# A change to a kernel

A Trainium2 kernel in raw Bass. Each change is traced through the code before it is run; then its result is given, and at the end why.

## The inputs

From the reference program:

~~~python
kernel_name = 'mk_decoder_postln_d2_seqx_r8_79bf08'
~~~

The reference program's inputs, by name, type and shape:

~~~text
x: float32 [16, 128, 256]
ctx_2048: float32 [16, 128, 256]
fside_S2_0: float32 [128]
L0_attn_w_attn: float32 [768, 256]
L0_attn_b_attn: float32 [768]
L0_attn_w_proj: float32 [256, 256]
L0_attn_b_proj: float32 [256]
L0_xattn_ssm_kernel: float32 [16, 256]
L0_xattn_D: float32 [16]
L0_ffn_W_g: float32 [1024, 256]
L0_ffn_W_u: float32 [1024, 256]
L0_ffn_W_d: float32 [256, 1024]
L1_attn_W_in: float32 [256, 1288]
L1_attn_conv_w: float32 [4, 768]
L1_attn_conv_b: float32 [768]
L1_attn_dt_bias: float32 [8]
L1_attn_A_log: float32 [8]
L1_attn_D: float32 [8]
L1_attn_norm_scale: float32 [512]
L1_attn_W_out: float32 [512, 256]
L1_xattn_k: float32 [16, 256]
L1_ffn_w_gate: float32 [1024, 256]
L1_ffn_w_up: float32 [1024, 256]
L1_ffn_w_down: float32 [256, 1024]
~~~

## The kernel

This version passes the check below. Parts that the changes do not touch are left out, as marked.

~~~python
from collections import namedtuple
from contextlib import ExitStack
import numpy as np
import concourse.bass as bass
from concourse import mybir
F32 = mybir.dt.float32
BF16 = mybir.dt.bfloat16
ALU = mybir.AluOpType
ACT = mybir.ActivationFunctionType
AX = mybir.AxisListType
P = 128
B, S, D = 16, 128, 256
# ... lines 13 to 15 left out
HM, J = 16, 8
# ... lines 17 to 19 left out
def upto(eng, sem, value):
    if not (isinstance(value, int) and value <= 0):
        eng.wait_ge(sem, value)
# ... lines 23 to 26 left out
def interleave(first, n_first, second, n_second, start):
    for i in range(max(n_first, start + n_second)):
        if i < n_first:
# ... lines 30 to 40 stand in the diff
        self.whole = ExitStack()
        self.scope = self.whole
        self.side = "left"
# ... lines 44 to 55 left out
def attention(ch, T, d, s):
# ... lines 57 to 66 left out
    mask = ch.sb("at_mask", [P, 2, S], BF16)
# ... lines 68 to 93 left out
    def sync(sp):
# ... lines 95 to 109 left out
        for dst, src in ((T["wgu0_low"], d["wgu0"][:, 0, :]), (T["wgu0_high"], d["wgu0"][:, 1, :].rearrange("p (a w) -> p a w", a=2)),
                         (T["wd0"][:, :, :], d["wd0"]), (T["toep"][:, :, :], d["toep0"]), (T["CTXT"][:, :, :], d["ctxT"]),
                         (T["mixD"][:, :], d["mixD"].partition_broadcast(P)), (T["tri"][:, :], d["tri"])):
            sp.dma_start(dst, src).then_inc(s["later_in"], 16)
        sp.wait_ge(s["later_in"], 112)
    def tensor(pe):
# ... lines 116 to 217 left out
        def x_turn(n):
# ... lines 219 to 250 left out
    def scalar(act):
        act.wait_ge(s["value_in"], 48)
        nc.scalar.copy(identb[:, :], ident[:, :])
        nc.scalar.copy(mask[:, :, :], maskf[:, :, :]).then_inc(s["consts"], 1)
        def keep_p(n, t):
# ... lines 256 to 284 left out
        def keep_x(n):
            if not 0 <= n < B:
                return
            act.wait_ge(s["x_made"], n + 1)
            nc.scalar.copy(XT[:, :, tok(n)], b1[:, 0:D].rearrange("p (c s) -> p c s", c=C)).then_inc(s["x_kept"], 1)
# ... lines 290 to 301 left out
    def vector(dve):
# ... lines 303 to 328 left out
        def sums(n):
            if not 0 <= n < B:
                return
            dve.wait_ge(s["back_made"], n + 1)
            nc.vector.reciprocal(RC[n % 2][:, :], b2[:, :].rearrange("p (h e) -> p h e", h=H0)[:, :, HD0]).then_inc(s["sum_inv"], 1)
# ... lines 334 to 340 left out
        def residual(n):
            if not 0 <= n < B:
                return
            dve.wait_ge(s["proj_made"], n + 1)
            dve.wait_ge(s["res_ready"], n + 1)
            nc.vector.tensor_tensor(Y[n % 3][:, :], b0[:, 0:D], XR[n % 2][:, :], ALU.add).then_inc(s["proj_kept"], 1)
        def stats(n):
            if not 0 <= n < B:
                return
            dve.wait_ge(s["proj_kept"], n + 1)
            nc.vector.bn_stats(ST[n % 2][:, :], Y[n % 3][:, :]).then_inc(s["stats1"], 1)
        def aggregate(n):
            if not 0 <= n < B:
                return
            held(dve, s["stats1"], n + 1, T["dve_passed"])
            nc.vector.bn_aggr(MV[n % 3][:, :], ST[n % 2][:, :]).then_inc(s["stats2"], 1)
        def norm_x(n):
            if not 0 <= n < B:
                return
            norm(dve, nc, Y[n % 3], X[:, n, :], MV[n % 3], RS[n % 2], s["rstd"], s["ln_done"], n)
# ... lines 361 to 380 left out
    def gpsimd(pool):
# ... lines 382 to 392 left out
        def residual(n):
# ... lines 394 to 400 left out
        def rstd(n):
            if not 0 <= n < B:
                return
            inv_std(pool, nc, T, MV[n % 3], VE[n % 2], RS[n % 2], T["eps5"], s["stats2"], s["eps_added"], s["rstd"], n)
        def step(i):
# ... lines 406 to 412 left out
            if i == 8:
                pool.wait_ge(s["later_in"], 112)
# ... lines 415 to 422 left out
def inv_std(pool, nc, T, mv, ve, rs, eps, stats, eps_added, rstd, b):
    pool.wait_ge(stats, b + 1)
    nc.gpsimd.tensor_tensor(ve[:, :], mv[:, 1:2], eps[:, :], ALU.add).then_inc(eps_added, 1)
    pool.wait_ge(eps_added, b + 1)
    nc.gpsimd.tensor_tensor(rs[:, :], ve[:, :], T["mhalf"][:, :], ALU.pow).then_inc(rstd, 1)
def norm(dve, nc, y, xn, mv, rs, rstd, ln_done, b):
    dve.wait_ge(rstd, b + 1)
    nc.vector.tensor_scalar(xn, y[:, :], mv[:, 0:1], rs[:, :], ALU.subtract, ALU.mult).then_inc(ln_done, 1)
HB, NI = B // 2, 2 * HM
def mixer(ch, T, d, s, before, name, toep, skip, banks):
# ... lines 433 to 439 left out
    def head(t):
        return t[:, :, :].rearrange("p c (b h j) -> p c h b j", b=B, h=HM)
    def sync(sp):
        if skip:
            sp.wait_ge(before["x_kept"], B)
            sp.wait_ge(before["diag_made"], HM)
# ... lines 446 to 448 left out
        else:
            sp.wait_ge(before["y1_made"], B)
# ... lines 451 to 477 left out
    def gpsimd(pool):
        def step(n):
            h, a = divmod(n, HM)
            if skip and n == 12:
                pool.wait_ge(before["x_kept"], B)
# ... lines 483 to 485 left out
            if not skip and a == 0:
                pool.wait_ge(before["x_kept"], HB * (h + 1))
# ... lines 488 to 494 left out
    def tensor(pe):
        def step(n):
            a = n % HM
            if skip and n == 0:
                pe.wait_ge(before["shifted"], 4 * B)
            if skip and n == 2:
                pe.wait_ge(before["back_kept"], B)
                pe.wait_ge(before["ct_kept"], B)
            if not skip and n == 0:
                pe.wait_ge(before["tapped"], CC * NG)
                pe.wait_ge(before["sz_made"], 4 * NG)
            if not skip and n == 1:
                pe.wait_ge(before["xs_kept"], B)
            if not skip and n == 2:
                pe.wait_ge(before["cbm_made"], B)
                pe.wait_ge(before["y1_made"], B)
# ... lines 511 to 516 left out
            if skip and n == 24:
# ... lines 518 to 521 left out
    def vector(dve):
        def times_q(n):
            h, a = divmod(n, HM)
            if skip and a == 0:
                dve.wait_ge(before["x_kept"], HB * (h + 1))
            dve.wait_ge(s["conved"], n + 1)
            upto(dve, s["reduced"], n - 1)
            for c in range(C):
                q = head(qt)[:, c, a, bass.ts(h, HB), :].unsqueeze(2).broadcast_to([P, HB, J, J])
                nc.vector.tensor_tensor(PR[n % 2][:, c, :, :].rearrange("p (b j) i -> p b j i", b=HB),
                                        bY[n % 3][c][:, :].rearrange("p (b j i) -> p b j i", b=HB, j=J), q, ALU.mult).then_inc(s["multed"], 1)
        def add_up(n):
            h, a = divmod(n, HM)
            dve.wait_ge(s["multed"], 2 * n + 2)
            if skip and n == HM:
                dve.wait_ge(s["signed"], 1)
            if not skip and n == 0:
                dve.wait_ge(before["y_made"], B)
                dve.wait_ge(before["args_made"], B)
            nc.vector.tensor_reduce(head(MIX)[:, :, a, bass.ts(h, HB), :], PR[n % 2][:, :, :, :].rearrange("p c (b j) i -> p c b j i", b=HB),
                                    op=ALU.add, axis=AX.X).then_inc(s["reduced"], 1)
        def step(n):
            times_q(n)
            if n:
                add_up(n - 1)
            if skip and n == 25:
                dve.wait_ge(s["totalled"], 1)
                nc.vector.tensor_scalar(T["wscale"][:, :], banks[0][:, 0:3], 1.0 / (FF * D), 1e-5, ALU.mult, ALU.max).then_inc(s["scales"], 1)
                dve.wait_ge(s["scales"], 1)
# ... lines 551 to 557 stand in the diff
        self.eng, self.sem, self.n = eng, sem, n
    def start(self, item):
        self.item, self.j = item, 0
    def __call__(self, instruction, wait=True):
# ... lines 562 to 565 left out
def ffn0(ch, T, d, s):
# ... lines 567 to 572 left out
    ST, MV, VE, RS = two("st", [P, 6]), two("mv", [P, 2]), two("ve", [P, 1]), two("rs", [P, 1])
# ... lines 574 to 580 left out
    def sync(sp):
# ... lines 582 to 585 left out
        for dst, src in later:
            sp.dma_start(dst, src).then_inc(s["later_in"], 16)
        sp.wait_ge(s["later_in"], 16 * len(later))
    def tensor(pe):
        def mix_turn(n):
            if not 0 <= n < B:
                return
            upto(pe, s["summed"], n)
            upto(pe, s["x_kept"], n - 9)
# ... lines 595 to 609 left out
        def gate(n, k):
# ... lines 611 to 613 left out
            upto(pe, s[f"silu{k}_made"], n)
# ... lines 615 to 623 left out
        def p_turn(n, k):
# ... lines 625 to 633 left out
        def down(n, k):
# ... lines 635 to 643 left out
        def x_turn(n):
# ... lines 645 to 647 left out
            pe.wait_ge(s["summed"], min(n + 10, B))
            upto(pe, s["x_kept"], n)
# ... lines 650 to 652 left out
        def step(i):
            mix_turn(i)
            gate(i - 3, 1)
            p_turn(i - 4, 0)
            p_turn(i - 4, 1)
            up(i - 3, 1)
            up(i - 3, 0)
            gate(i - 3, 0)
            x_turn(i - 9)
# ... lines 662 to 668 stand in the diff
                return
            act.wait_ge(s["q_turned"], n + 1)
            upto(act, s["u0_made"], n - 1)
            upto(act, s["g0_made"], n - 1)
            nc.scalar.copy(QT[n % 2][:, :, :], bQT[:, 0:D].rearrange("p (c s) -> p c s", c=C)).then_inc(s["q_kept"], 1)
        def silu(n, k):
            if not 0 <= n < B:
                return
            act.wait_ge(s[f"g{k}_made"], n + 1)
            act.wait_ge(s["inv_made"], n + 1)
            upto(act, s[f"p{k}_made"], n - 1)
            nc.scalar.activation(SL[n % 2][:, bass.ts(k, 512)], bG[k][:, :], ACT.Silu, scale=INV[n % 4][:, :]).then_inc(s[f"silu{k}_made"], 1)
        def keep_p(n, k):
# ... lines 682 to 686 left out
        def keep_x(n):
            if not 0 <= n < B:
                return
            act.wait_ge(s["x_turned"], n + 1)
            nc.scalar.copy(XT[:, :, tok(n)], b5[:, 0:D].rearrange("p (c s) -> p c s", c=C)).then_inc(s["x_kept"], 1)
        def step(i):
            keep_q(i)
            keep_p(i - 1, 0)
            keep_p(i - 1, 1)
# ... lines 696 to 702 stand in the diff
                return
            dve.wait_ge(s["mix_turned"], n + 1)
            nc.vector.tensor_tensor(Y[n % 2][:, :], b5[:, 0:D], X[:, n, :], ALU.add).then_inc(s["summed"], 1)
        def stats(n):
            if not 0 <= n < B:
                return
            dve.wait_ge(s["summed"], n + 1)
            nc.vector.bn_stats(ST[n % 2][:, :], Y[n % 2][:, :]).then_inc(s["stats1"], 1)
        def aggregate(n):
            if not 0 <= n < B:
                return
            upto(dve, s["va"], n - 1)
            held(dve, s["stats1"], n + 1, T["dve_passed"])
            nc.vector.bn_aggr(MV[n % 2][:, :], ST[n % 2][:, :]).then_inc(s["stats2"], 1)
        def norm_x(n):
            if not 0 <= n < B:
                return
            norm(dve, nc, Y[n % 2], X[:, n, :], MV[n % 2], RS[n % 2], s["rstd"], s["normed"], n)
# ... lines 721 to 744 left out
        def multiply(n, k):
            if not 0 <= n < B:
                return
            dve.wait_ge(s[f"silu{k}_made"], n + 1)
# ... lines 749 to 752 left out
        def add_down(n):
# ... lines 754 to 757 left out
        def stats3(n):
# ... lines 759 to 763 left out
            nc.vector.bn_aggr(MV3[n % 2][:, :], ST3[n % 2][:, :]).then_inc(s["stats3"], 1)
        def norm_out(n):
# ... lines 766 to 768 left out
        def step(i):
            add_x(i)
            quantise(i - 2)
            norm_out(i - 5)
            multiply(i - 3, 0)
            multiply(i - 3, 1)
            stats(i)
            norm_x(i - 1)
            peak(i - 1)
            add_down(i - 4)
            step_size(i - 1)
# ... lines 780 to 786 stand in the diff
                return
            inv_std(pool, nc, T, MV[n % 2], VE[n % 2], RS[n % 2], T["eps5"], s["stats2"], s["eps_added"], s["rstd"], n)
        def rstd3(n):
            if not 0 <= n < B:
                return
            inv_std(pool, nc, T, MV3[n % 2], VE3[n % 2], RS3[n % 2], T["eps5"], s["stats3"], s["eps_added3"], s["rstd3"], n)
        def rms(n):
# ... lines 794 to 796 left out
            pool.wait_ge(s["rstd"], n + 1)
# ... lines 798 to 811 left out
        def step(i):
            rstd(i)
            rms(i)
            rstd3(i - 3)
            step_back(i)
        return step
    return Stage(sync, tensor, scalar, vector, gpsimd)
NH, HP = 8, 64
DI = NH * HP
CC = (DI + 2 * P) // P
def late_tiles(ch, T):
    for n, shape in (("win", [P, C, DI + CC * P]), ("wout", [P, 4, D]), ("ns", [P, 4]), ("cw", [P, CC, 4]), ("cb", [P, CC]), ("dcol", [P, 4]),
# ... lines 824 to 838 left out
GB = 2
GS_ = GB * S
NG = B // GB
UNITS = [("x", r) for r in range(CC)] + [("z", r) for r in range(4)]
NU = len(UNITS)
def state_space(ch, T, d, s, before):
# ... lines 845 to 853 left out
    XC, SZ = two("xc", [P, CC, GS_]), two("sz", [P, 4, GS_])
# ... lines 855 to 857 left out
    Y, ST, MV, VE, RS = two("y", [P, D]), two("st", [P, 6]), two("mv", [P, 2]), two("ve", [P, 1]), two("rs", [P, 1])
    bT, bCB, bX0, bX1, bX2, bY, bXT, bO = T["banks"]
    bX = [bX0, bX1, bX2]
    row_in = [ch.sem(f"ss_row_in{k}") for k in range(2)]
    X, XT, DT, CUM, ident, tri, win, wout, cw, cb, dcol = (T[n] for n in ("X", "XT", "DT", "CUM", "ident", "tri", "win", "wout", "cw", "cb", "dcol"))
    ea = ch.sb("dt_ea", [P, NH])
    dtf = ch.sb("dt_f", [P, 512])
    du, de, dt_, dr, dz, dz2, dp, dm, da = (ch.sb(f"dt_{n}", [P, B, NH]) for n in "u e t r z z2 p m a".split())
    cumt = ch.sb("dt_cumt", [P, S])
    dt_made, dt_kept, dt_turned, dt_exped, math, pre, cum_made, cum_kept, cum_out, wout_made = (
        ch.sem(f"dt_{n}") for n in "made kept turned exped math pre cum_made cum_kept cum_out wout_made".split())
    def sync(sp):
        sp.wait_ge(cum_kept, 1)
        sp.dma_start(T["cum_rows"], cumt[:, :]).then_inc(cum_out, 16)
        sp.wait_ge(cum_out, 16)
        for a in range(B):
            upto(sp, s["args_made"], a - 1)
# ... lines 875 to 886 stand in the diff
            mm.then_inc(dt_turned, 1)
        def unit(g, n):
            if not 0 <= g < NG:
                return
            kind, r = UNITS[n]
            if n == 0:
                pe.wait_ge(before["x_kept"], GB * (g + 1))
            if g == 0 and n == 0:
                pe.wait_ge(before["later_in"], 160)
            if g == 0 and n < 3:
                pe.wait_ge(before[("silu1_made", "p1_made", "p0_made")[n]], B)
            back = NU * g + n - len(bX)
            if back >= 0:
                if UNITS[back % NU][0] == "x":
                    pe.wait_ge(s["tapped"], CC * (back // NU) + back % NU + 1)
                else:
                    pe.wait_ge(s["sz_made"], 4 * (back // NU) + back % NU - CC + 1)
            off = DI + P * r if kind == "x" else P * r
            for h in range(C):
                m = nc.tensor.matmul(bX[(NU * g + n) % 3][:, 0:GS_], win[:, h, off:off + P], XT[:, h, bass.ts(g, GS_)], start=(h == 0), stop=(h == C - 1))
            m.then_inc(s["unit_made"], 1)
        def x_back(n):
# ... lines 909 to 915 left out
        def c_times_b(n):
# ... lines 917 to 921 left out
            if n == 0:
                pe.wait_ge(cum_kept, 2)
            nc.tensor.matmul(bCB[:, 0:S], xc[:, 4, t], xc[:, 5, t], start=True, stop=True).then_inc(s["cb_made"], 1)
        def scan(n):
# ... lines 926 to 929 left out
            pe.wait_ge(s["m_made"], n + 1)
            for h in range(NH):
# ... lines 932 to 943 stand in the diff
                return
            pe.wait_ge(s["y2_made"], n + 1)
            upto(pe, s["out_free"], n)
            if n == 0:
                pe.wait_ge(wout_made, 4)
# ... lines 949 to 980 stand in the diff
            x_back(GB * (i - 1))
            unit(i, 4)
            square_sum(GB * (i - 2))
            unit(i, 5)
            x_back(GB * (i - 1) + 1)
            unit(i, 6)
            c_times_b(GB * (i - 1) + 1)
            unit(i, 7)
            out_product(GB * (i - 2))
            unit(i, 8)
# ... lines 991 to 1002 stand in the diff
            if not 0 <= g < NG:
                return
            act.wait_ge(s["unit_made"], NU * g + r + 1)
# ... lines 1006 to 1009 left out
            nc.scalar.activation(XC[g % 2][:, r, :], bX[(NU * g + r) % 3][:, 0:GS_], ACT.Identity, scale=cw[:, r, 3:4],
                                 bias=cb[:, r:r + 1]).then_inc(s["tap3_made"], 1)
        def gate(g, r):
            if not 0 <= g < NG:
                return
            act.wait_ge(s["unit_made"], NU * g + CC + r + 1)
            if r == 0:
                upto(act, s["y2_made"], GB * (g - 1))
            nc.scalar.activation(SZ[g % 2][:, r, :], bX[(NU * g + CC + r) % 3][:, 0:GS_], ACT.Silu).then_inc(s["sz_made"], 1)
        def silu(g):
            if not 0 <= g < NG:
                return
            act.wait_ge(s["tapped"], CC * g + CC)
            nc.scalar.activation(XC[g % 2][:, :, :], XC[g % 2][:, :, :], ACT.Silu).then_inc(s["xc_made"], 1)
        def keep_xs(n):
            if not 0 <= n < B:
                return
            act.wait_ge(s["xs_turned"], n + 1)
            upto(act, s["xdt_made"], n - 1)
            nc.scalar.copy(XS[n % 2][:, :], bXT[:, :]).then_inc(s["xs_kept"], 1)
        def floor(n):
            if not 0 <= n < B:
                return
            act.wait_ge(s["args_made"], n + 1)
            nc.scalar.activation(LA[n % 2][:, :, :], LA[n % 2][:, :, :], ACT.Relu).then_inc(s["floored"], 1)
        def decay(n):
            if not 0 <= n < B:
                return
            act.wait_ge(s["floored"], n + 1)
            nc.scalar.activation(LA[n % 2][:, :, :], LA[n % 2][:, :, :], ACT.Exp, scale=-1.0).then_inc(s["exped"], 1)
        def square(n):
            if not 0 <= n < B:
                return
            act.wait_ge(s["y2_made"], n + 1)
            upto(act, s["ss_made"], n - 1)
            nc.scalar.activation(SQ[n % 2][:, :, :], Y2[n % 2][:, :, :], ACT.Square).then_inc(s["sq_made"], 1)
        def keep_x(n):
            if not 0 <= n < B:
                return
# ... lines 1049 to 1076 stand in the diff
            square(GB * (i - 2) + 1)
            gate(i, 1)
# ... lines 1079 to 1106 stand in the diff
            chain(nc.vector.tensor_tensor(dz[:, :, :], de[:, :, :], dr[:, :, :], ALU.mult))
            chain(nc.vector.tensor_tensor(dz2[:, :, :], dz[:, :, :], dz[:, :, :], ALU.mult))
            chain(nc.vector.tensor_scalar(dp[:, :, :], dz2[:, :, :], 1.0 / 15, None, ALU.mult))
            for n in (13, 11, 9, 7, 5, 3):
                chain(nc.vector.scalar_tensor_tensor(dp[:, :, :], dp[:, :, :], 1.0 / n, dz2[:, :, :], ALU.add, ALU.mult))
            chain(nc.vector.scalar_tensor_tensor(dt_[:, :, :], dp[:, :, :], 1.0, dz[:, :, :], ALU.add, ALU.mult))
            chain(nc.vector.scalar_tensor_tensor(DT[:, :, :], dt_[:, :, :], 2.0, dm[:, :, :], ALU.mult, ALU.add))
            ec = ea[:, :].unsqueeze(1).broadcast_to([P, B, NH])
            chain(nc.vector.scalar_tensor_tensor(da[:, :, :], DT[:, :, :], -1.0, ec, ALU.mult, ALU.mult))
        def taps(g, r):
            if not 0 <= g < NG:
                return
            u = CC * g + r
            bank = bX[(NU * g + r) % 3][:, 0:GS_].rearrange("p (b s) -> p b s", b=GB)
# ... lines 1121 to 1129 left out
        def mask(n):
            if not 0 <= n < B:
                return
            dve.wait_ge(s["cb_made"], n + 1)
            nc.vector.tensor_tensor(CBM[n % 2][:, :], bCB[:, 0:S], tri[:, :], ALU.mult).then_inc(s["cbm_made"], 1)
        def matrix(n):
            if not 0 <= n < B:
                return
            dve.wait_ge(s["exped"], n + 1)
            dve.wait_ge(s["cbm_made"], n + 1)
            nc.vector.tensor_tensor(LA[n % 2][:, :, :], LA[n % 2][:, :, :], CBM[n % 2][:, :].unsqueeze(1).broadcast_to([P, NH, S]),
                                    ALU.mult).then_inc(s["m_made"], 1)
        def add_skip(n):
            if not 0 <= n < B:
                return
            dve.wait_ge(s["y_made"], n + 1)
            dve.wait_ge(s["xds_made"], n + 1)
            nc.vector.tensor_tensor(Y1[n % 2][:, :, :], bY[:, :].rearrange("p (r s) -> p r s", r=4), XDS[n % 2][:, :, :], ALU.add).then_inc(s["y1_made"], 1)
        def gated(n):
            if not 0 <= n < B:
                return
            dve.wait_ge(s["y1_made"], n + 1)
            dve.wait_ge(s["sz_made"], 4 * (n // GB) + 4)
            upto(dve, s["out_made"], n - 1)
            upto(dve, s["sq_made"], n - 1)
            nc.vector.tensor_tensor(Y2[n % 2][:, :, :], Y1[n % 2][:, :, :], SZ[(n // GB) % 2][:, :, tok(n % GB)], ALU.mult).then_inc(s["y2_made"], 1)
        def variance(n):
            if not 0 <= n < B:
                return
            dve.wait_ge(s["ss_made"], n + 1)
            upto(dve, s["ry_made"], n - 1)
            nc.vector.tensor_scalar(VY[n % 2][:, :], bT[:, D:D + 1], 1.0 / DI, 1e-5, ALU.mult, ALU.add).then_inc(s["vy_made"], 1)
        def residual(n):
            if not 0 <= n < B:
                return
            dve.wait_ge(s["out_made"], n + 1)
            dve.wait_ge(s["ry_made"], n + 1)
            upto(dve, s["normed"], n - 1)
            nc.vector.scalar_tensor_tensor(Y[n % 2][:, :], bO[:, 0:D], RY[n % 2][:, :], X[:, n, :], ALU.mult, ALU.add).then_inc(s["out_free"], 1)
        def stats(n):
            if not 0 <= n < B:
                return
            dve.wait_ge(s["out_free"], n + 1)
            nc.vector.bn_stats(ST[n % 2][:, :], Y[n % 2][:, :]).then_inc(s["stats1"], 1)
        def aggregate(n):
            if not 0 <= n < B:
                return
            held(dve, s["stats1"], n + 1, T["dve_passed"])
            nc.vector.bn_aggr(MV[n % 2][:, :], ST[n % 2][:, :]).then_inc(s["stats2"], 1)
        def norm_x(n):
            if not 0 <= n < B:
# ... lines 1181 to 1194 stand in the diff
            taps(i, 3)
            taps(i, 4)
            gated(GB * (i - 2) + 1)
            variance(GB * (i - 2))
            stats(GB * (i - 3) + 1)
            taps(i, 5)
            matrix(GB * (i - 1))
            mask(GB * (i - 1) + 1)
            aggregate(GB * (i - 3) + 1)
            norm_x(GB * (i - 3))
            matrix(GB * (i - 1) + 1)
            add_skip(GB * (i - 1))
            residual(GB * (i - 2))
            variance(GB * (i - 2) + 1)
            stats(GB * (i - 2))
            gated(GB * (i - 1))
            norm_x(GB * (i - 3) + 1)
# ... lines 1212 to 1223 stand in the diff
        for r_ in range(4):
            nc.gpsimd.tensor_scalar(T["wout"][:, r_, :], T["wout"][:, r_, :], T["ns"][:, r_:r_ + 1], None, ALU.mult).then_inc(wout_made, 1)
        def args(n):
# ... lines 1227 to 1230 left out
            if n == 0:
                pool.wait_ge(cum_kept, 2)
            upto(pool, s["y_made"], n - 1)
            nc.gpsimd.tensor_tensor(LA[k][:, :, :], CUM[:, bass.ts(n, NH)].unsqueeze(2).broadcast_to([P, NH, S]), ROW[k][:, :, :],
                                    ALU.subtract).then_inc(s["args_made"], 1)
        def root(n):
            if not 0 <= n < B:
                return
            pool.wait_ge(s["vy_made"], n + 1)
            upto(pool, s["out_free"], n - 1)
            nc.gpsimd.tensor_tensor(RY[n % 2][:, :], VY[n % 2][:, :], T["mhalf"][:, :], ALU.pow).then_inc(s["ry_made"], 1)
        def add_squares(n):
# ... lines 1243 to 1249 left out
        def skip(n):
# ... lines 1251 to 1253 left out
            if n == 0:
                pool.wait_ge(before["downed"], B)
# ... lines 1256 to 1258 left out
        def x_dt(n):
            if not 0 <= n < B:
                return
            held(pool, s["xs_kept"], n + 1, T["pool_passed"])
            upto(pool, s["y_made"], n - 1)
            nc.gpsimd.tensor_tensor(XDT[n % 2][:, :].rearrange("p (h e) -> p h e", h=NH), XS[n % 2][:, :].rearrange("p (h e) -> p h e", h=NH),
                                    DT[:, n, :].unsqueeze(2).broadcast_to([P, NH, HP]), ALU.mult).then_inc(s["xdt_made"], 1)
        def rstd(n):
            if not 0 <= n < B:
                return
            inv_std(pool, nc, T, MV[n % 2], VE[n % 2], RS[n % 2], T["eps5"], s["stats2"], s["eps_added"], s["rstd"], n)
        def step(i):
            args(GB * i)
            root(GB * (i - 2) + 1)
            args(GB * i + 1)
            add_squares(GB * (i - 1))
            skip(GB * i)
            x_dt(GB * i)
            rstd(GB * (i - 2))
            x_dt(GB * i + 1)
            root(GB * (i - 1))
# ... lines 1280 to 1286 stand in the diff
    def two(name, shape, dt=F32, n=2):
        return [ch.sb(f"f1_{name}{k}", shape, dt) for k in range(n)]
    bo, had, ws32 = (T[n] for n in ("bo", "had", "ws32"))
# ... lines 1290 to 1293 left out
    SL, H, H2 = two("silu", [P, FF]), two("h", [P, FF]), two("hmix", [P, FF])
# ... lines 1295 to 1297 left out
    ST, MV, VE, RS, NR = two("st", [P, 6]), two("mv", [P, 2]), two("ve", [P, 1]), two("rs", [P, 1]), two("nr", [P, 1])
# ... lines 1299 to 1304 left out
    names = ("consts mix_turned skip_made skip_free summed stats1 stats2 eps_added rstd offset normed peaks inv_made scaled shifted "
# ... lines 1306 to 1308 left out
             "stats31 stats3 eps_added3 rstd3 offset3 o_made skip_in").split()
# ... lines 1310 to 1320 left out
    def tensor(pe):
        def mix_turn(n):
            if not 0 <= n < B:
                return
            upto(pe, s["summed"], n)
# ... lines 1326 to 1328 left out
        def skip(n):
            if not 0 <= n < B:
                return
            pe.wait_ge(s["skip_in"], n + 1)
            nc.tensor.matmul(b5[:, D:2 * D], bo[:, :], E[n % 2][:, :], start=True, stop=True).then_inc(s["skip_made"], 1)
# ... lines 1334 to 1345 left out
        def gate(n, k):
# ... lines 1347 to 1392 left out
        def down(n):
# ... lines 1394 to 1396 left out
            pe.wait_ge(s["summed"], min(n + 8, B))
# ... lines 1398 to 1416 left out
    def scalar(act):
        act.wait_ge(s["consts"], 1)
        def norm_x(n):
            if not 0 <= n < B:
                return
            act.wait_ge(s["offset"], n + 1)
            nc.scalar.activation(X[:, n, :], Y[n % 2][:, :], ACT.Identity, scale=RS[n % 2][:, :], bias=NR[n % 2][:, :]).then_inc(s["normed"], 1)
# ... lines 1424 to 1429 left out
        def silu(n, k):
            if not 0 <= n < B:
                return
            act.wait_ge(s[f"g{k}_made"], n + 1)
            act.wait_ge(s["gs_made"], n + 1)
            upto(act, s[f"h{k}_made"], n - 1)
            nc.scalar.activation(SL[n % 2][:, bass.ts(k, 512)], bG[k][:, :], ACT.Silu, scale=GS[n % 4][:, :]).then_inc(s[f"silu{k}_made"], 1)
# ... lines 1437 to 1461 left out
        def norm_out(n):
# ... lines 1463 to 1481 left out
    def vector(dve):
# ... lines 1483 to 1494 left out
        def add_mix(n):
# ... lines 1496 to 1500 left out
            nc.vector.tensor_tensor(Y[n % 2][:, :], b5[:, 0:D], U2[n % 2][:, :], ALU.add).then_inc(s["summed"], 1)
        def stats(n):
            if not 0 <= n < B:
                return
            dve.wait_ge(s["summed"], n + 1)
            nc.vector.bn_stats(ST[n % 2][:, :], Y[n % 2][:, :]).then_inc(s["stats1"], 1)
        def aggregate(n):
            if not 0 <= n < B:
                return
            upto(dve, s["offset"], n - 1)
            held(dve, s["stats1"], n + 1, T["dve_passed"])
            nc.vector.bn_aggr(MV[n % 2][:, :], ST[n % 2][:, :]).then_inc(s["stats2"], 1)
# ... lines 1513 to 1539 left out
        def multiply(n, k):
            if not 0 <= n < B:
                return
            dve.wait_ge(s[f"silu{k}_made"], n + 1)
# ... lines 1544 to 1571 left out
        def add_down(n):
# ... lines 1573 to 1578 left out
        def stats3(n):
# ... lines 1580 to 1583 left out
        def aggregate3(n):
# ... lines 1585 to 1588 left out
            nc.vector.bn_aggr(MV3[n % 2][:, :], ST3[n % 2][:, :]).then_inc(s["stats3"], 1)
# ... lines 1590 to 1610 left out
    def gpsimd(pool):
# ... lines 1612 to 1615 left out
        def first(n):
# ... lines 1617 to 1652 left out
        def rstd(n):
            if not 0 <= n < B:
                return
            k = n % 2
            inv_std(pool, nc, T, MV[k], VE[k], RS[k], T["eps5"], s["stats2"], s["eps_added"], s["rstd"], n)
            pool.wait_ge(s["rstd"], n + 1)
            nc.gpsimd.tensor_scalar(NR[k][:, :], MV[k][:, 0:1], RS[k][:, :], -1.0, ALU.mult, ALU.mult).then_inc(s["offset"], 1)
# ... lines 1660 to 1681 left out
F0 = ("later_in mix_turned summed stats1 stats2 eps_added rstd normed peaks scaled shifted q_made q_turned q_kept "
      "g0_made g1_made u0_made u1_made silu0_made silu1_made p0_made p1_made p0_turned p1_turned p0_kept p1_kept "
      "downed down_free stats31 stats3 eps_added3 rstd3 normed3 x_turned x_kept va vb vc rstd2 inv_made").split()
SS = ("ones_set unit_made tap3_made tap tapped xc_made xs_turned xs_kept xds_made xdt_made cb_made cbm_made args_made floored exped m_made "
      "sz_made y_made y1_made y2_made sq_made sq_half sq_added ss_made vy_made ry_made out_made out_free stats1 stats2 "
      "eps_added rstd normed x_turned x_kept").split()
M1 = "kv_made conved multed reduced staged_in".split()
def program(nc, d, out):
    ch = Chip(nc)
    with ch.whole:
        T = {n: ch.sb(n, s, t) for n, s, t in (
# ... lines 1693 to 1696 left out
            ("wscale", [P, 3], F32), ("DT", [P, B, 8], F32), ("CUM", [P, S], F32), ("tri", [P, P], F32),
# ... lines 1698 to 1705 left out
        def tiles(f, *a, side="left", keep=None):
            ch.side = side
            with ExitStack() as own:
                ch.scope = own
                made = f(ch, T, *a)
                if keep is not None:
# ... lines 1712 to 1718 left out
        with ExitStack() as group:
            sa, sm = sems("at_", AT), sems("m0_", M0)
            m0 = tiles(mixer, d, sm, sa, "m0", T["toep"], True, G[4:8] + G[2:4], keep=group)
            at = tiles(attention, d, sa)
            tiles(staging_tiles)
            start, na = B + 2, B + 8
            with nc.Block() as block:
                @block.sync
                def _(sp):
                    at.sync(sp)
                    m0.sync(sp)
                @block.tensor
                def _(pe):
                    interleave(at.tensor(pe), na, m0.tensor(pe), NI, start)
                @block.scalar
                def _(act):
                    step = at.scalar(act)
                    for i in range(na):
                        step(i)
# ... lines 1738 to 1744 stand in the diff
        done()
        with ExitStack() as last:
            with ExitStack() as group:
                sf, ss, sm = sems("f0_", F0), sems("ss_", SS), sems("m1_", M1)
                tiles(late_tiles, keep=group)
                st = tiles(state_space, d, ss, sf, keep=group)
# ... lines 1751 to 1757 stand in the diff
                        f0.sync(sp)
                        st.sync(sp)
# ... lines 1760 to 1786 stand in the diff
                @block.sync
                def _(sp):
# ... lines 1789 to 1804 stand in the diff
    import concourse.bacc as _bacc
    from concourse import mybir as _mybir
    from concourse.bass_utils import run_bass_kernel_spmd as _run
# ... lines 1808 to 1827 left out
    lay = {
# ... lines 1829 to 1851 left out
        "tri": _np.triu(_np.ones((128, 128), _np.float32)),
# ... lines 1853 to 1873 left out
~~~

## The check

Each version is built for the chip and then run in the instruction-level simulator with its race detector on. The run must end, and the outputs must be finite and agree with the reference within bounds. A version can fail by a data race, a semaphore race, a deadlock, NaN or inf, wrong values, a read of memory that it has not written, or a refusal by the build. The simulator fills memory that was never written with NaN and refuses most reads of bytes that still belong to an earlier tile.

## Change 1, to the kernel above

~~~diff
--- before.py
+++ after.py
@@ -30,11 +30,9 @@
             first(i)
         if i >= start:
             second(i - start)
-def run(step, n):
-    for i in range(n):
+def run(step, first, stop):
+    for i in range(first, stop):
         step(i)
-def step_from(step, first):
-    return lambda i: step(first + i)
 class Chip:
     def __init__(self, nc):
         self.nc = nc
@@ -551,7 +549,7 @@
                 nc.vector.reciprocal(T["inv_w"][:, :], T["wscale"][:, :]).then_inc(s["scales"], 1)
             if n == NI - 1:
                 add_up(n)
-        return step
+        return step, times_q, add_up
     return Stage(sync, tensor, scalar, vector, gpsimd)
 class Chain:
     def __init__(self, eng, sem, n):
@@ -662,7 +660,7 @@
             down(i - 4, 0)
             q_turn(i - 2)
             down(i - 4, 1)
-        return step
+        return step, p_turn, down, x_turn
     def scalar(act):
         def keep_q(n):
             if not 0 <= n < B:
@@ -696,7 +694,7 @@
             silu(i, 1)
             silu(i, 0)
             keep_x(i - 6)
-        return step
+        return step, keep_p, keep_x
     def vector(dve):
         def add_x(n):
             if not 0 <= n < B:
@@ -780,7 +778,7 @@
             stats3(i - 4)
             aggregate(i)
             lift(i - 1)
-        return step
+        return step, add_down, stats3, norm_out
     def gpsimd(pool):
         def rstd(n):
             if not 0 <= n < B:
@@ -875,12 +873,13 @@
             sp.dma_start(ROW[a % 2][:, :, :].rearrange("p h s -> p (h s)"),
                          T["cum_rows"].rearrange("(b h) s -> b (h s)", b=B)[bass.ds(a, 1), :].broadcast_to([P, NH * S])).then_inc(row_in[a % 2], 16)
     def tensor(pe):
-        def front():
+        def dt_product():
             pe.wait_ge(before["x_kept"], B)
             for c in range(C):
                 for j in range(4):
                     mm = nc.tensor.matmul(bY[32 * j:32 * j + 32, :], T["wdt"][:, c, :], XT[:, c, bass.ts(j, 512)], start=(c == 0), stop=(c == C - 1))
             mm.then_inc(dt_made, 1)
+        def dt_turn():
             pe.wait_ge(dt_kept, 1)
             for c in range(4):
                 mm = nc.tensor.transpose(bO[:, bass.ts(c, P)], dtf[:, bass.ts(c, P)], ident[:, :])
@@ -932,12 +931,12 @@
                 o = HP * (h % 2)
                 m = nc.tensor.matmul(bY[o:o + HP, bass.ts(h // 2, S)], XDT[n % 2][:, bass.ts(h, HP)], LA[n % 2][:, h, :], start=True, stop=True)
             m.then_inc(s["y_made"], 1)
-        def square_sum(n):
+        def square_sum(n, turned=None):
             if not 0 <= n < B:
                 return
             pe.wait_ge(s["sq_added"], n + 1)
             upto(pe, s["vy_made"], n)
-            upto(pe, s["x_kept"], n - 4 - n % 2)
+            upto(pe, s["x_kept"], n - 4 - n % 2 if turned is None else turned)
             nc.tensor.matmul(bT[:, D:D + 1], SQ[n % 2][:, 0, :], ones[:, :], start=True, stop=True).then_inc(s["ss_made"], 1)
         def out_product(n):
             if not 0 <= n < B:
@@ -949,32 +948,28 @@
             for r in range(4):
                 m = nc.tensor.matmul(bO[:, 0:D], Y2[n % 2][:, r, :], wout[:, r, :], start=(r == 0), stop=(r == 3))
             m.then_inc(s["out_made"], 1)
-        def x_turn(n):
+        def x_turn(n, summed=None):
             if not 0 <= n < B:
                 return
             pe.wait_ge(s["normed"], n + 1)
             upto(pe, s["x_kept"], n)
-            pe.wait_ge(s["vy_made"], min(n + 6 - n % 2, B))
+            pe.wait_ge(s["vy_made"], n + 6 - n % 2 if summed is None else summed)
             for h in range(C):
                 m = nc.tensor.transpose(bT[:, bass.ts(h, S)], X[:, n, bass.ts(h, P)], ident[:, :])
             m.then_inc(s["x_turned"], 1)
+        def sums():
+            pe.wait_ge(s["ones_set"], 1)
+            pe.wait_ge(math, 15)
+            av = da[:, :, :].rearrange("p b h -> p (b h)")
+            nc.tensor.matmul(bCB[:, S:2 * S], av, tri[:, :], start=True, stop=True)
+            nc.tensor.matmul(bCB[:, 0:S], tri[:, :], av, start=True, stop=True).then_inc(cum_made, 1)
         def step(i):
-            if i == 1:
-                front()
             unit(i, 0)
             scan(GB * (i - 2) + 1)
-            if i > 1:
-                c_times_b(GB * (i - 1))
+            c_times_b(GB * (i - 1))
             unit(i, 1)
             x_turn(GB * (i - 5))
             unit(i, 2)
-            if i == 1:
-                pe.wait_ge(s["ones_set"], 1)
-                pe.wait_ge(math, 15)
-                av = da[:, :, :].rearrange("p b h -> p (b h)")
-                nc.tensor.matmul(bCB[:, S:2 * S], av, tri[:, :], start=True, stop=True)
-                nc.tensor.matmul(bCB[:, 0:S], tri[:, :], av, start=True, stop=True).then_inc(cum_made, 1)
-                c_times_b(0)
             out_product(GB * (i - 3) + 1)
             unit(i, 3)
             x_turn(GB * (i - 5) + 1)
@@ -991,12 +986,22 @@
             scan(GB * (i - 1))
             unit(i, 9)
             square_sum(GB * (i - 2) + 1)
-        def head(k):
-            unit(0, k)
-        return step, head
+        def begin(f0_p_turn, f0_down, f0_x_turn):
+            f0_p_turn(15, 0); f0_p_turn(15, 1); f0_x_turn(10); f0_x_turn(11); f0_down(15, 0); f0_down(15, 1); f0_x_turn(12); unit(0, 0); f0_x_turn(13)
+            unit(0, 1); f0_x_turn(14); unit(0, 2); f0_x_turn(15); unit(0, 3); dt_product(); unit(0, 4); unit(0, 5); dt_turn(); unit(0, 6); unit(0, 7)
+            unit(0, 8); unit(0, 9); unit(1, 0); x_back(0); unit(1, 1); sums(); unit(1, 2); unit(1, 3); c_times_b(0); x_back(1); unit(1, 4); unit(1, 5)
+            unit(1, 6); unit(1, 7); unit(1, 8); unit(1, 9); c_times_b(1); scan(0)
+        def end(mix):
+            scan(13); x_turn(6, 12); x_back(14); c_times_b(14); x_turn(7, 12); x_back(15); c_times_b(15); out_product(11); x_turn(8, 12); scan(14)
+            x_turn(9, 12); scan(15); out_product(12); mix(0); square_sum(12, 10); x_turn(10, 13); mix(1); x_turn(11, 13); mix(2); out_product(13)
+            square_sum(13, 12); mix(3); mix(4); out_product(14); square_sum(14, 12); mix(5); mix(6); out_product(15); square_sum(15, 12)
+            x_turn(12, 16); mix(7); x_turn(13, 16); mix(8); x_turn(14, 16); mix(9); x_turn(15, 16); mix(10); mix(11); mix(12); mix(13); mix(14)
+            mix(15); mix(16); mix(17)
+        return step, begin, end
     def scalar(act):
-        def front():
+        def a_exp():
             nc.scalar.activation(ea[:, :], T["a_log"][:, :], ACT.Exp)
+        def dt_exp():
             act.wait_ge(pre, 1)
             nc.scalar.activation(de[:, :, :], de[:, :, :], ACT.Exp).then_inc(dt_exped, 1)
         def tap3(g, r):
@@ -1049,28 +1054,19 @@
             act.wait_ge(s["x_turned"], n + 1)
             nc.scalar.copy(XT[:, :, tok(n)], bT[:, 0:D].rearrange("p (c s) -> p c s", c=C)).then_inc(s["x_kept"], 1)
         def step(i):
-            if i == 1:
-                front()
             tap3(i, 0)
-            if i > 1:
-                floor(GB * (i - 1))
+            floor(GB * (i - 1))
             tap3(i, 1)
             square(GB * (i - 2))
             keep_x(GB * (i - 5))
             tap3(i, 2)
-            if i > 1:
-                decay(GB * (i - 1))
+            decay(GB * (i - 1))
             tap3(i, 3)
             keep_x(GB * (i - 5) + 1)
             keep_xs(GB * (i - 1))
             tap3(i, 4)
-            if i > 1:
-                floor(GB * (i - 1) + 1)
+            floor(GB * (i - 1) + 1)
             tap3(i, 5)
-            if i == 1:
-                floor(0)
-                decay(0)
-                floor(1)
             keep_xs(GB * (i - 1) + 1)
             decay(GB * (i - 1) + 1)
             gate(i, 0)
@@ -1079,28 +1075,30 @@
             silu(i)
             gate(i, 2)
             gate(i, 3)
-        def head(k):
-            if k == 0:
-                act.wait_ge(before["later_in"], 160)
-            if k < CC:
-                tap3(0, k)
-            else:
-                gate(0, k - CC)
-                if k == CC + 1:
-                    silu(0)
-        return step, head
+        def begin(f0_keep_p, f0_keep_x):
+            act.wait_ge(before["later_in"], 160)
+            f0_keep_p(15, 0); f0_keep_p(15, 1); f0_keep_x(10); f0_keep_x(11); f0_keep_x(12); tap3(0, 0); f0_keep_x(13); tap3(0, 1); f0_keep_x(14)
+            tap3(0, 2); f0_keep_x(15); tap3(0, 3); tap3(0, 4); tap3(0, 5); gate(0, 0); a_exp(); dt_exp(); gate(0, 1); silu(0); gate(0, 2); tap3(1, 0)
+            gate(0, 3); keep_xs(0); tap3(1, 1); tap3(1, 2); tap3(1, 3); keep_xs(1); tap3(1, 4); tap3(1, 5); gate(1, 0); gate(1, 1); silu(1); floor(0)
+            gate(1, 2); decay(0); gate(1, 3); floor(1); decay(1)
+        def end():
+            square(12); keep_x(6); keep_xs(14); keep_x(7); floor(14); decay(14); floor(15); decay(15); keep_xs(15); keep_x(8); keep_x(9); square(13)
+            keep_x(10); keep_x(11); square(14); square(15); keep_x(12); keep_x(13); keep_x(14); keep_x(15)
+        return step, begin, end
     def vector(dve):
-        def front():
+        chain = Chain(dve, math, 0)
+        chain.start(0)
+        def dt_copy():
             dve.wait_ge(dt_made, 1)
             nc.vector.tensor_copy(dtf[:, :], bY[:, :]).then_inc(dt_kept, 1)
+        def dt_first():
             dve.wait_ge(dt_turned, 1)
-            chain = Chain(dve, math, 0)
-            chain.start(0)
             bc = T["dt_bias"][:, :].unsqueeze(1).unsqueeze(1).broadcast_to([P, 4, 4, NH])
             chain(nc.vector.tensor_tensor(du[:, :, :].rearrange("p (j c) h -> p j c h", j=4),
                                           bO[:, :].rearrange("p (c j w) -> p j c w", c=4, j=4)[:, :, :, 0:NH], bc, ALU.add))
             nc.vector.tensor_scalar(dm[:, :, :], du[:, :, :], 0.0, None, ALU.max)
             nc.vector.scalar_tensor_tensor(de[:, :, :], du[:, :, :], -1.0, du[:, :, :], ALU.mult, ALU.min).then_inc(pre, 1)
+        def dt_rest():
             dve.wait_ge(dt_exped, 1)
             chain(nc.vector.tensor_scalar(dt_[:, :, :], de[:, :, :], 2.0, None, ALU.add))
             chain(nc.vector.reciprocal(dr[:, :, :], dt_[:, :, :]))
@@ -1181,14 +1179,7 @@
                 return
             norm(dve, nc, Y[n % 2], X[:, n, :], MV[n % 2], RS[n % 2], s["rstd"], s["normed"], n)
         def step(i):
-            if i == 1:
-                front()
             taps(i, 0)
-            if i == 1:
-                dve.wait_ge(cum_made, 1)
-                nc.vector.tensor_copy(cumt[:, :], bCB[:, S:2 * S]).then_inc(cum_kept, 1)
-                nc.vector.tensor_copy(CUM[:, :], bCB[:, 0:S]).then_inc(cum_kept, 1)
-                mask(0)
             taps(i, 1)
             taps(i, 2)
             residual(GB * (i - 3) + 1)
@@ -1212,12 +1203,24 @@
             aggregate(GB * (i - 2))
             add_skip(GB * (i - 1) + 1)
             mask(GB * i)
-        def head(k):
-            if k == 0:
-                dve.wait_ge(before["later_in"], 160)
-            if k < CC:
-                taps(0, k)
-        return step, head
+        def keep_sums():
+            dve.wait_ge(cum_made, 1)
+            nc.vector.tensor_copy(cumt[:, :], bCB[:, S:2 * S]).then_inc(cum_kept, 1)
+            nc.vector.tensor_copy(CUM[:, :], bCB[:, 0:S]).then_inc(cum_kept, 1)
+        def begin(f0_add_down, f0_stats3, f0_norm_out):
+            dve.wait_ge(before["later_in"], 160)
+            f0_norm_out(14); f0_add_down(15); f0_stats3(15); taps(0, 0); f0_norm_out(15); taps(0, 1); taps(0, 2); taps(0, 3); dt_copy(); taps(0, 4)
+            dt_first(); taps(0, 5); dt_rest(); taps(1, 0); keep_sums(); taps(1, 1); taps(1, 2); taps(1, 3); taps(1, 4); taps(1, 5); mask(0); mask(1)
+            matrix(0); matrix(1); add_skip(0); mask(2); gated(0); add_skip(1)
+        def end(times_q, add_up):
+            mask(15); matrix(14); matrix(15); add_skip(14); norm_x(10); residual(11); stats(11); aggregate(11); add_skip(15); gated(13); times_q(0)
+            variance(12); norm_x(11); add_up(0); times_q(1); residual(12); stats(12); aggregate(12); add_up(1); times_q(2); norm_x(12); variance(13)
+            gated(14); add_up(2); residual(13); stats(13); aggregate(13); times_q(3); add_up(3); times_q(4); gated(15); variance(14); norm_x(13)
+            add_up(4); residual(14); stats(14); aggregate(14); times_q(5); add_up(5); norm_x(14); times_q(6); variance(15); add_up(6); residual(15)
+            stats(15); aggregate(15); times_q(7); add_up(7); norm_x(15); times_q(8); add_up(8); times_q(9); add_up(9); times_q(10); add_up(10)
+            times_q(11); add_up(11); times_q(12); add_up(12); times_q(13); add_up(13); times_q(14); add_up(14); times_q(15); add_up(15); times_q(16)
+            add_up(16); times_q(17)
+        return step, begin, end
     def gpsimd(pool):
         pool.wait_ge(before["later_in"], 160)
         nc.gpsimd.memset(ones[:, :], 1.0).then_inc(s["ones_set"], 1)
@@ -1280,7 +1283,11 @@
             add_squares(GB * (i - 1) + 1)
             skip(GB * i + 1)
             rstd(GB * (i - 2) + 1)
-        return step
+        def end(mix):
+            args(14); args(15); x_dt(14); skip(14); rstd(10); root(11); x_dt(15); mix(0); skip(15); add_squares(12); mix(1); rstd(11); mix(2)
+            root(12); add_squares(13); mix(3); rstd(12); mix(4); root(13); mix(5); add_squares(14); rstd(13); mix(6); root(14); add_squares(15)
+            mix(7); rstd(14); mix(8); mix(9); root(15); mix(10); rstd(15); mix(11); mix(12); mix(13); mix(14); mix(15); mix(16); mix(17)
+        return step, end
     return Stage(sync, tensor, scalar, vector, gpsimd)
 def ffn1(ch, T, d, out):
     nc = ch.nc
@@ -1738,7 +1745,7 @@
                     m0.scalar(act)
                 @block.vector
                 def _(dve):
-                    interleave(at.vector(dve), na, m0.vector(dve), NI, start)
+                    interleave(at.vector(dve), na, m0.vector(dve)[0], NI, start)
                 @block.gpsimd
                 def _(pool):
                     interleave(at.gpsimd(pool), na, m0.gpsimd(pool), NI, start)
@@ -1751,7 +1758,7 @@
                 f0 = tiles(ffn0, d, sf, side="right")
                 tiles(last_tiles, side="right", keep=last)
                 m1 = tiles(mixer, d, sm, ss, "m1", T["toep"], False, [G[2], G[3], G[4], G[6], G[1], G[5]], side="right", keep=group)
-                nf, n_head, n_space, heads_at, mix_at = B + 9, NU, NG + 5, B + 3, NG
+                nf, n_mixed = B + 3, 18
                 with nc.Block() as block:
                     @block.sync
                     def _(sp):
@@ -1760,27 +1767,36 @@
                         m1.sync(sp)
                     @block.tensor
                     def _(pe):
-                        step, head = st.tensor(pe)
-                        interleave(f0.tensor(pe), nf, head, n_head, heads_at)
-                        interleave(step_from(step, 1), n_space - 1, m1.tensor(pe), NI, mix_at - 1)
+                        (f0_step, *f0_last), (step, begin, end), mix = f0.tensor(pe), st.tensor(pe), m1.tensor(pe)
+                        run(f0_step, 0, nf)
+                        begin(*f0_last)
+                        run(step, 2, NG)
+                        end(mix)
+                        run(mix, n_mixed, NI)
                     @block.scalar
                     def _(act):
-                        step, head = st.scalar(act)
-                        interleave(f0.scalar(act), nf, head, n_head, heads_at)
-                        for i in range(1, n_space):
-                            step(i)
+                        (f0_step, *f0_last), (step, begin, end) = f0.scalar(act), st.scalar(act)
+                        run(f0_step, 0, B)
+                        begin(*f0_last)
+                        run(step, 2, NG)
+                        end()
                         m1.scalar(act)
                     @block.vector
                     def _(dve):
-                        step, head = st.vector(dve)
-                        interleave(f0.vector(dve), nf, head, n_head, heads_at)
-                        interleave(step_from(step, 1), n_space - 1, m1.vector(dve), NI, mix_at - 1)
+                        (f0_step, *f0_last), (step, begin, end), (mix, *parts) = f0.vector(dve), st.vector(dve), m1.vector(dve)
+                        run(f0_step, 0, nf)
+                        begin(*f0_last)
+                        run(step, 2, NG)
+                        end(*parts)
+                        run(mix, n_mixed, NI)
                     @block.gpsimd
                     def _(pool):
                         f0_step = f0.gpsimd(pool)
-                        for i in range(nf):
-                            f0_step(i)
-                        interleave(st.gpsimd(pool), n_space, m1.gpsimd(pool), NI, mix_at - 1)
+                        run(f0_step, 0, B + 4)
+                        (step, end), mix = st.gpsimd(pool), m1.gpsimd(pool)
+                        run(step, 0, NG - 1)
+                        end(mix)
+                        run(mix, n_mixed, NI)
             done()
             f1 = tiles(ffn1, d, out, keep=last)
             with nc.Block() as block:
@@ -1789,16 +1805,16 @@
                     f1.sync(sp)
                 @block.tensor
                 def _(pe):
-                    run(f1.tensor(pe), B + 9)
+                    run(f1.tensor(pe), 0, B + 9)
                 @block.scalar
                 def _(act):
-                    run(f1.scalar(act), B + 9)
+                    run(f1.scalar(act), 0, B + 9)
                 @block.vector
                 def _(dve):
-                    run(f1.vector(dve), B + 9)
+                    run(f1.vector(dve), 0, B + 9)
                 @block.gpsimd
                 def _(pool):
-                    run(f1.gpsimd(pool), B + 9)
+                    run(f1.gpsimd(pool), 0, B + 9)
             done()
 def kernel(**inputs):
     import numpy as _np
~~~

### Trace

1. Hunks in order. `run` takes `first, stop`; `step_from` goes. Mixer vector returns `step, times_q, add_up`. ffn0 tensor, scalar and vector return their late parts. `front` splits into `dt_product`/`dt_turn`, `a_exp`/`dt_exp`, `dt_copy`/`dt_first`/`dt_rest` (banks bY, bO; `dt_made`, `dt_kept`, `dt_turned`, `pre`, `dt_exped`, `math`). `square_sum` and `x_turn` take explicit counts (bT; `x_kept`, `vy_made`). `sums` and `keep_sums` are split out (bCB, `cum_made`, `cum_kept`). `begin` and `end` lists replace the first and last steps on PE, ACT and DVE; Pool gets only `end`. The attention block takes `[0]`. The loops become f0 19/16/19/20, steps 2..7 (Pool 0..6), then mixer from 18. ffn1's calls gain 0.

2. Is any call lost or doubled in f0? PE at i=18 reaches `p_turn(14)`, `down(14)`, `x_turn(9)`; `begin` adds 15, 15 and 10..15. ACT at i=15 reaches `keep_p(14)`, `keep_x(9)`; `begin` adds 15 and 10..15. DVE at i=18 reaches `norm_out(13)`, `add_down(14)`, `stats3(14)`, `multiply(15)`; `begin` adds `norm_out` 14 and 15, `add_down(15)`, `stats3(15)`. Pool's `rstd3(15)` falls at i=18. All complete in the printed calls.

3. Same count in the state space. Steps 0 and 1 on DVE held taps of groups 0 and 1, masks 0..2, matrices 0 and 1, skips 0 and 1, `gated(0)`: the list matches. Step 7 ends with `mask(14)`, `matrix(13)`, `add_skip(13)`, `norm_x(9)`, `residual(10)`, `variance(11)`, `gated(12)`; `end` supplies mask 15, matrix 14-15, skip 14-15, norm 10-15, residual 11-15, variance 12-15, gated 13-15. PE step 7 ends at `scan(12)`, `x_turn(5)`, `out_product(10)`, `square_sum(11)`, `c_times_b(13)`; `end` continues each to 15. Pool step 6 leaves args 13, `rstd(9)`, `root(10)`, `add_squares(11)`; `end` continues. DVE mixer does `times_q` to 17 and `add_up` to 16, then `step(18)` does `times_q(18)`, `add_up(17)`. No gap.

4. Can `begin` lock up? PE `x_turn(10)`, `x_turn(11)`, `down(15)`, `x_turn(12)`, `unit(0,0)`, `x_turn(13)` face ACT `keep_x(10..12)`, `tap3(0,0)`, `keep_x(13)`: the same order. DVE `taps(0,0)` precedes `norm_out(15)`, which `x_turn(15)` needs; `tap3(0,0)` needs only `unit_made` 1. `dt_product` needs f0 `x_kept` 16: ACT's `keep_x(15)` follows `tap3(0,2)`, fed by `unit(0,2)`, already issued. `unit(0,3)` needs `tapped` 1. `dt_turn` needs `dt_copy`, after `taps(0,3)`. `unit(0,8)` needs `tapped` 6, after `dt_first`, whose `dt_turned` is earlier on PE. `unit(1,0)` has back 7, `sz_made` 2; `gate(0,1)` follows `dt_exp`, fed by `pre`. It advances.

5. `sums` waits `math` 15. Chained calls: du 1, then dt_, dr, dz, dz2, dp 5, loop 6, dt_, DT, da 3: 15. `chain` now lives across functions with its count kept; the taps between use semaphore `tap`. `unit(1,3)` needs `tapped` 7, from `taps(1,0)`, placed before `keep_sums`. `c_times_b(0)` needs `cum_kept` 2. `mask(1)` before `matrix(0)` needs `c_times_b(1)`, which PE issues before `scan(0)`. CBM has two slots; `mask(2)` follows `matrix(0)` on DVE. `scan(1)` then `c_times_b(2)` need `matrix(1)`, `add_skip(0)`, all ahead of `mask(2)`.

6. Are banks taken over early? `unit(0,0..2)` keeps `silu1_made`, `p1_made`, `p0_made` at B. bY, bO, bXT and bCB are written only after `dt_product`'s `x_kept` wait. `a_exp` has no increment, but `dt_exp` follows it directly and the old code paired them likewise; `ea` is first read at `da`, ordered through `dt_exped` and the chain.

7. bT is the sharpest point: TensorE write, ACT read and DVE read in one bank would be a collision by the Trainium skill's PSUM page. Middle trip i=5: `x_turn(0)` waits `vy_made` 6; sums 0..5 issued. i=7: `x_turn(4)` waits 10, sums issued 10; `square_sum(10)` waits `x_kept` 6, turns issued 6. `end`: `x_turn(6..9, 12)` after 12 sums; `square_sum(12, 10)` after 10 turns; `x_turn(10, 13)`, `x_turn(11, 13)` after 13 sums; sums 13, 14, 15 with 12 after 12 turns; turns 12..15 with 16. Each count equals what was issued before it, so both readers of the other kind are finished every time. Closed.

8. Can `end` lock? `scan(13)` needs `matrix(13)` and `add_skip(12)` from step 7. `args(15)` needs `y_made` 14. ACT `floor(15)` then precedes `keep_xs(15)`; PE `x_back(15)` needs only `keep_xs(14)`. `scan(14)` needs `x_dt(14)`, `matrix(14)`. `scan(15)` needs `x_turn(9)`, so `keep_x(8)`, after `keep_xs(15)`: fed. `out_product(12)` needs `residual(11)`, ahead of `add_skip(15)`. PE `mix(2)` needs `y1_made` 16, from `add_skip(15)`, which precedes `times_q(0)`.

9. Pool `mix(0)` now precedes `skip(15)`, while `add_skip(15)` needs `xds_made` 16. The printed wait there is `x_kept` 8, from `keep_x(7)`, reachable. But `m1.sync` waits `y1_made` B before its transfers. Would Pool's step await those? Lines 488 to 494 are left out, so a cycle there is not shown.

10. Later parts: `root(12)` after Pool `mix(2)`; `residual(12)` needs it; PE has mix 0 and 1 before. `residual(13)` needs `root(13)` after `mix(4)`; PE has mix 0..2 earlier. `out_product(14)` needs `residual(13)`. `residual(15)` needs `root(15)` after Pool `mix(9)`; with three KV slots that needs `conved` 7, PE `mix(6)`, ahead of `x_turn(12,16)`; `root(15)` also needs `variance(15)`, which DVE does before `residual(15)`. `mix(8)` needs `multed` 12 from `times_q(5)`, earlier. `x_turn(15)` needs `norm_x(15)`, after `times_q(7)`, `conved` 8. No cycle.

11. `later_in` 160 is now awaited by ACT before `keep_p(15)` and by DVE before `norm_out(14)`. Were the loads gated on a later f0 event, this would lock; lines 582 to 585 are left out and nothing printed gates them.

12. Weighing: nothing printed fails. The riskiest new access is the regrouped bT traffic, closed by `square_sum(12, 10)` and `x_turn(12, 16)`. The remaining risk is a deadlock in hidden waits of Pool's mixer step or f0's sync, or a hidden alias of KV. A pass is forecast.

Verdict before the run: it passes the check (chance of passing: 77 in 100).

### Result

The version failed with a data race.

~~~text
RaceCondition: Single-core race (core 0)
READ(ss_ysum1) without proper synchronization with prior op WRITE(ss_ysum1) which is DVE instruction #867, but this READ is only synchronized with DVE instructions through #865.
Prior Instruction I-7353 : DVE TensorTensor wait:S[ss_xds_made]>=16 out=[dt.float32@ss_ysum1_set:[[512, 128], [1, 512]]] in=[dt.float32@bank5_set:[[512, 128], [1, 512]], dt.float32@wd0_set+1536:[[2048, 128], [1, 512]]] op=AluOpType.add  update:S[ss_y1_made]++1
Current Instruction I-7358 : DVE TensorTensor wait:S[ss_sq_made]>=12 out=[dt.float32@ss_y21_set:[[512, 128], [1, 512]]] in=[dt.float32@ss_ysum1_set:[[512, 128], [1, 512]], dt.float32@ss_sz0_set+128:[[1024, 128], [256, 4], [1, 128]]] op=AluOpType.mult  update:S[ss_y2_made]++1
~~~

## Trying a fix

The prior instruction, DVE #867, waits `xds_made` 16, so it is `add_skip(15)` and writes Y1[1] (`ss_ysum1`). The current one waits `sq_made` 12, so it is `gated(13)`, which reads Y1[1]. It must read what `add_skip(13)` left, and its wait for `y1_made` 14 covers only that write. The change's DVE `end` prints `add_skip(15); gated(13)`, so item 13 is overwritten before it is read; an added wait would only give item 15's data. The old step ran `gated(13)` before even `add_skip(14)`. A repair has to put the read before the second write into that slot. The other printed pairs hold: `gated(12)` is in step 7, `gated(14)` and `gated(15)` have no later write, and `begin` puts `gated(0)` before step 2's `add_skip(2)`.

~~~diff
--- before.py
+++ after.py
@@ -1214,5 +1214,5 @@
             matrix(0); matrix(1); add_skip(0); mask(2); gated(0); add_skip(1)
         def end(times_q, add_up):
-            mask(15); matrix(14); matrix(15); add_skip(14); norm_x(10); residual(11); stats(11); aggregate(11); add_skip(15); gated(13); times_q(0)
+            mask(15); matrix(14); matrix(15); add_skip(14); norm_x(10); residual(11); stats(11); aggregate(11); gated(13); add_skip(15); times_q(0)
             variance(12); norm_x(11); add_up(0); times_q(1); residual(12); stats(12); aggregate(12); add_up(1); times_q(2); norm_x(12); variance(13)
             gated(14); add_up(2); residual(13); stats(13); aggregate(13); times_q(3); add_up(3); times_q(4); gated(15); variance(14); norm_x(13)
~~~

With the swap, `gated(13)` reads item 13 before `add_skip(15)` writes the slot. Its waits are met without `add_skip(15)`: `out_made` 12 is already awaited by `residual(11)`, `sq_made` 12 comes from `square(11)` in step 7, and `y1_made` 14 and `sz_made` 28 come from earlier work. So the swap adds no cycle. The remaining risk is a fault hidden behind this one, in the mixer's left-out waits or in space shared with the mixer's tiles. A pass is likely. Chance of passing: 85 in 100.

The patched version failed with a data race.

~~~text
RaceCondition: Single-core race (core 0)
WRITE(ss_ysum1) without proper synchronization with prior op READ(ss_ysum1) which is DVE instruction #867, but this WRITE is only synchronized with DVE instructions through #865.
Prior Instruction I-7355 : DVE TensorTensor wait:S[ss_sq_made]>=12 out=[dt.float32@ss_y21_set:[[512, 128], [1, 512]]] in=[dt.float32@ss_ysum1_set:[[512, 128], [1, 512]], dt.float32@ss_sz0_set+128:[[1024, 128], [256, 4], [1, 128]]] op=AluOpType.mult  update:S[ss_y2_made]++1
Current Instruction I-7358 : DVE TensorTensor wait:S[ss_xds_made]>=16 out=[dt.float32@ss_ysum1_set:[[512, 128], [1, 512]]] in=[dt.float32@bank5_set:[[512, 128], [1, 512]], dt.float32@wd0_set+1536:[[2048, 128], [1, 512]]] op=AluOpType.add  update:S[ss_y1_made]++1
~~~

### A second try, on top of the first

The first try's order was right but fell short. The message now shows the reverse pair: prior DVE #867 waits `sq_made` 12, so it is `gated(13)` reading Y1[1]; the current write waits `xds_made` 16, so it is `add_skip(15)`. Nothing DVE waited for shows #867 finished. Before the change, PE ran `square_sum(13)`, which waits through `square(13)` for `y2_made` 14, ahead of `scan(15)`, so `y_made` 16 implied `gated(13)`. The change's PE `end` prints `scan(15)` ahead of both `square_sum(12, 10)` and `square_sum(13, 12)`, so that chain is gone. The repair has to supply the slot's release: `add_skip(n)` waits for `y2_made` n - 1, the increment of `gated(n - 2)`. Moving `scan(15)` behind `square_sum(13, 12)` would lock, since `mix(2)` ahead of it needs `y1_made` 16.

~~~diff
--- before.py
+++ after.py
@@ -1143,4 +1143,5 @@
             dve.wait_ge(s["y_made"], n + 1)
             dve.wait_ge(s["xds_made"], n + 1)
+            upto(dve, s["y2_made"], n - 1)
             nc.vector.tensor_tensor(Y1[n % 2][:, :, :], bY[:, :].rearrange("p (r s) -> p r s", r=4), XDS[n % 2][:, :, :], ALU.add).then_inc(s["y1_made"], 1)
         def gated(n):
~~~

`add_skip(15)` now waits for `y2_made` 14, which `gated(13)` supplies just ahead of it. Every other `add_skip(n)` also follows its `gated(n - 2)`: step 2 follows `begin`'s `gated(0)`, and `add_skip(14)` follows step 7's `gated(12)`. No cycle is added, and `upto` skips the counts of 0 and below. The other DVE slots have printed releases: `normed` for Y, ST and MV, `ry_made` for VY, `reduced` for PR. Another lost chain in left-out lines is the remaining risk. Chance of passing: 83 in 100.

The patched version passed the check.

The first try's run shows that the earlier place alone does not satisfy the check, and the pass shows that the place and the wait together do; the version was not run on a chip. Apart from the one swap the lists stay as they are. The wait stands in every `add_skip` from item 2 on; where a chain already shows `gated(n - 2)` finished, it asks for nothing more. In try 2, "waits through `square(13)`" rests on the left-out lines of `add_squares`, so that link is likely. Try 2's "The other DVE slots have printed releases" passes over CBM: `mask` has no wait for `m_made`, and its release rests on PE issuing `scan(n - 2)`, which waits for `m_made`, before `c_times_b(n)`. Try 1 looked at order only and did not ask which wait shows `gated(13)` finished before `add_skip(15)`.

## Why change 1 failed

A slot of a two-slot buffer may be rewritten once its last reader is known to have finished. That takes the read issued first and a wait or an explicit drain that shows it done; queue order on DVE does not satisfy the check. Before the change the first half came from the step, where at i = 8 `gated(GB * (i - 2) + 1)` stands before `add_skip(GB * (i - 1) + 1)`, and the second from PE's order of steps 8 and 9 and also from DVE's own waits between the two, such as `aggregate(11)`'s for `stats1` 12.

With the failing order the wait alone would deadlock (not run).

A chip would be harmed by the failing order: the Trainium skill's TensorE page calls DVE strict FIFO, so `gated(13)` would read item 15's sums, its tail possibly stale (not run). The swap removes that fault. The wait was added because the check asks for it; no run shows that a chip would go wrong with the swap alone, where the read stands first in the queue.

The trace in hindsight. Step 3 is true as a count of calls, but it stopped there. It checked that `end` supplies "skip 14-15" and "gated 13-15" and closed with "No gap". That shows each call is present once; the order of calls sharing a two-slot buffer was assumed. Steps 8 to 10 then walked `end` for cycles, and step 8 leaned on `add_skip(15)` preceding `times_q(0)` without noticing that `gated(13)` stands between them.

The printed code was enough for the order: `Y1[n % 2]` puts 13 and 15 in one slot, and setting the old i = 8 order beside the new list shows the swap. It was enough for the suspicion of the missing wait too: `add_skip` had none on `y2_made`, so its safety hung on other waits, and the new PE list moves `scan(15)` ahead of `square_sum(13, 12)` while the new DVE list puts `gated(13)` behind `aggregate(11)`.

Step 7 did the bT counts carefully, but Y1 got no such check. Step 12 is the false step: "nothing printed fails" is untrue, the riskiest access was the reuse of Y1, and the remaining risk did not lie only in hidden waits or a hidden alias. The trace named neither half of the fault, and the patched version needed a cure for each.

To carry over. When a stepped loop is unrolled into a hand-ordered list, check for each buffer of k slots that the last reader of item n is issued before the writer of item n + k, and that a wait still shows that reader finished: reordering another engine's list can remove a chain that supplied it.
